# Two decoder layers: four attentions, feed-forward and top-2 mixture of experts

A Trainium2 kernel in raw Bass, and a series of changes to it. Each change is traced through the code, then its result is given.

`attention_part` runs four attention calls for eight batch lanes, the first layer's feed-forward and the router of the second. Its steps are sorted by the times in `AT` and `LAG` and issued on each engine's own queue. Q and K are split into BF16 parts, scores for the row maxima go through the two PSUM banks in `s1`, and `row_max` turns them into `neg_max`. `moe_part` takes 23 slot tiles of 256 rows through expert weights split into high and low parts, with `rows`, `w1`, `w2`, `result` and others double-buffered by tile parity; Pool scatter-adds each `result[i]` into `x_rows`, and a last layer norm writes the output. Order between engines comes from explicit semaphores: compute instructions and `sem_inc` calls raise them by one, each DMA by 16.

## The inputs

The reference program's inputs, by name, type and shape:

~~~text
x: float32 [8, 256, 256]
ctx_1024: float32 [8, 256, 256]
L0_xattn_mmha_wq: float32 [256, 256]
L0_xattn_mmha_wq_b: float32 [256]
L0_xattn_mmha_wk: float32 [256, 256]
L0_xattn_mmha_wk_b: float32 [256]
L0_xattn_mmha_wv: float32 [256, 256]
L0_xattn_mmha_wv_b: float32 [256]
L0_xattn_mmha_wo: float32 [256, 256]
L0_xattn_mmha_wo_b: float32 [256]
L0_xattn_mha_wq: float32 [256, 256]
L0_xattn_mha_wq_b: float32 [256]
L0_xattn_mha_wk: float32 [256, 256]
L0_xattn_mha_wk_b: float32 [256]
L0_xattn_mha_wv: float32 [256, 256]
L0_xattn_mha_wv_b: float32 [256]
L0_xattn_mha_wo: float32 [256, 256]
L0_xattn_mha_wo_b: float32 [256]
L0_xattn_ln1_g: float32 [256]
L0_xattn_ln1_b: float32 [256]
L0_xattn_ln2_g: float32 [256]
L0_xattn_ln2_b: float32 [256]
L0_xattn_ln3_g: float32 [256]
L0_xattn_ln3_b: float32 [256]
L0_xattn_ffn_w1: float32 [256, 1024]
L0_xattn_ffn_b1: float32 [1024]
L0_xattn_ffn_w2: float32 [1024, 256]
L0_xattn_ffn_b2: float32 [256]
L1_xattn_sa_wq: float32 [256, 256]
L1_xattn_sa_bq: float32 [256]
L1_xattn_sa_wk: float32 [256, 256]
L1_xattn_sa_bk: float32 [256]
L1_xattn_sa_wv: float32 [256, 256]
L1_xattn_sa_bv: float32 [256]
L1_xattn_sa_wo: float32 [256, 256]
L1_xattn_sa_bo: float32 [256]
L1_xattn_ca_wq: float32 [256, 256]
L1_xattn_ca_bq: float32 [256]
L1_xattn_ca_wk: float32 [256, 256]
L1_xattn_ca_bk: float32 [256]
L1_xattn_ca_wv: float32 [256, 256]
L1_xattn_ca_bv: float32 [256]
L1_xattn_ca_wo: float32 [256, 256]
L1_xattn_ca_bo: float32 [256]
L1_xattn_ln1_g: float32 [256]
L1_xattn_ln1_b: float32 [256]
L1_xattn_ln2_g: float32 [256]
L1_xattn_ln2_b: float32 [256]
L1_xattn_ln3_g: float32 [256]
L1_xattn_ln3_b: float32 [256]
L1_xattn_router_w: float32 [256, 8]
L1_xattn_router_b: float32 [8]
L1_xattn_e_w1: float32 [8, 256, 1024]
L1_xattn_e_b1: float32 [8, 1024]
L1_xattn_e_w2: float32 [8, 1024, 256]
L1_xattn_e_b2: float32 [8, 256]
~~~

## The kernel

This version passes the check below. Parts that the changes do not touch are left out, as marked.

~~~python
from contextlib import ExitStack
import numpy as np
import concourse.bass as bass
from concourse import mybir
F32 = mybir.dt.float32
F32R = mybir.dt.float32r
BF16 = mybir.dt.bfloat16
U32 = mybir.dt.uint32
I32 = mybir.dt.int32
ALU = mybir.AluOpType
ACT = mybir.ActivationFunctionType
AX_X = mybir.AxisListType.X
P = 128
B, S, D = 8, 256, 256
H, DK = 16, 16
FF, E = 1024, 8
TILES = S // P
KC = D // P
FC = FF // P
HPC = H // KC
CALLS = 4
NCALL = CALLS * B
ALL_TILES = B * TILES
EPS = 1e-5
SCALE = DK ** -0.5
MASKED = -1e30
GROUP = 256
GT = GROUP // P
TOP = 2
REGION = 2 * B * S
EXPERT_TILES = REGION // GROUP
SLOT_TILES = (TOP * B * S + E * (GROUP - 1)) // GROUP
assert SLOT_TILES % 2 == 1
PAIRS = SLOT_TILES // 2
PLACES = SLOT_TILES + 2
X_TILES = E * EXPERT_TILES + 1
MORE = SLOT_TILES - E
TOKEN, EXPERT, SHARE = D, D + 1, D + 2
ROW = D + 3
SCATTERS = 16 * TOP * TILES
FILLED = 16 * E
FFN, FINAL = "ffn", "final"
PARTS = 3
Q_PART_OF_ROWS = (0, 0, 0, 1, 1, 2)
K_PART_OF_ROWS = (0, 1, 2, 0, 1, 0)
PRODUCT_ROWS = len(Q_PART_OF_ROWS) * DK
SHIFT_PARTS = 2
SCORE_ROWS = PRODUCT_ROWS + SHIFT_PARTS
CAUSAL = (True, False, True, False)
PRE, POST = (0, 1, FFN), (3, FINAL)
HALF = H // 2
CONTEXTS = 3
WORK_BANKS = 3
SLOT = 16
WARM = 40
LAG = {"scalar": {"T": 0.1, "q": 1.4, "k": 1.7, "v": 2.0, "out_T": 0.1, "up": 1.4, "head": 0.6, "shift": 0.5, "final_T": 0.5, "out": 1.4, "scale": 2.4},
# ... lines 57 to 59 left out
AT = {"shares": (68.5, 71.5, 74.0, 77.0), "fill": 79.0, "ln": -7.4, "T": -1.9, "q": 0.4, "k": -0.9, "v": 6.4, "bias": 11.7, "context": 8.3, "max": 14.8, "shift": 28.3, "head": 32.8, "weigh0": 43.7,
      "weigh1": 50.0, "turn": 52.5, "out_T": 55.0, "wo": 56.5, "ffn_ln": 59.5, "ffn_T": 62.7, "ffn_bias": 67.4, "up": (68.0, 73.3, 75.1, 76.7),
      "down": (79.0, 81.5), "final_ln": 59.3, "final_T": 64.7, "store": 63.1, "router": 65.5, "rank": 67.7, "scatter": 85.5, "post_ln": -15.3}
PACE = {"max": 0.77, "head": 1.06}
def by_three(lane, stage):
    return stage in POST and lane < B - 1
def plan_norm(at, lane, stage):
    return [(at, kind, lane, stage) for kind in (("ln", "scale", "gain") if by_three(lane, stage) else ("ln", "apply"))]
# ... lines 68 to 94 left out
STEPS = sorted([step for n in range(NCALL) for step in plan_call(n)] + plan_fetches(), key=lambda step: step[0])
def count_steps():
    place, total = {}, {}
    for _, kind, lane, arg in STEPS:
        place[kind, lane, arg] = total.get(kind, 0)
        total[kind] = total.get(kind, 0) + 1
    return place, total
PLACE, TOTAL = count_steps()
USES = {"T": 1, "q": 1, "k": 1, "v": 1, "shift": 1, "turn": 2, "out_T": 1, "wo": 1, "up": 1, "down": 1, "final_T": 1, "router": 1, "rank": 1}
# ... lines 104 to 110 left out
WORK = count_work()
def build(nc, t, out):
    with ExitStack() as ctx:
        def sb(name, shape, dt=F32):
            return ctx.enter_context(nc.sbuf_tensor(name, shape, dt))
        x_rows = nc.dram_tensor("x_rows", [P * ALL_TILES + 2 * GROUP, D], F32).ap()
        slots_x = nc.dram_tensor("slots_x", [X_TILES * GROUP, ROW], F32).ap()
# ... lines 118 to 127 left out
def attention_part(nc, t, x_rows, slots_x, ident, minus_half, eps, w1, w2, b1_expert, tile_expert, tile_source):
    with ExitStack() as ctx:
        def sb(name, shape, dt=F32):
            return ctx.enter_context(nc.sbuf_tensor(name, shape, dt))
        def ring(n, name, shape, dt=F32):
            return [sb(f"{name}{i}", shape, dt) for i in range(n)]
        def psum(name):
            return ctx.enter_context(nc.psum_tensor(name, [P, 512], F32))
        def sem(name):
            return ctx.enter_context(nc.semaphore(name))
# ... lines 138 to 142 left out
        def of_columns(n):
            nonlocal at
            at += n
            return columns[:, at - n:at]
        bq, bk, bv = ([of_columns(KC) for c in range(CALLS)] for _ in range(3))
        b1 = of_columns(FC)
        pre_gain, pre_shift = ({k: of_columns(KC) for k in PRE} for _ in range(2))
        def of_row(i):
            return row[:, i * D:(i + 1) * D]
        bo = {c: of_row(c) for c in range(CALLS)}
        bo[FFN] = of_row(CALLS)
        gain = {k: of_row(CALLS + 1 + i) for i, k in enumerate(POST)}
        shift = {k: of_row(CALLS + 1 + len(POST) + i) for i, k in enumerate(POST)}
        router_b = row[:, (CALLS + 1 + 2 * len(POST)) * D:]
        router_w = sb("router_w", [P, KC, E])
        mask_qk = sb("mask_qk", [P, 2, P])
        x_row = ring(B, "x", [P, TILES, ROW])
        x = [r[:, :, 0:D] for r in x_row]
        cT = ring(CONTEXTS, "cT", [P, KC, S])
        q_stack = ring(3, "q_stack", [P, H, S], BF16)
        k_stack = ring(3, "k_stack", [P, H, S], BF16)
        v = ring(3, "v", [P, TILES, H, 2 * DK])
        h = ring(2, "h", [P, TILES, D])
        hT = ring(2, "hT", [P, KC, S])
        h_of = {FFN: sb("h_ffn", [P, TILES, D])}
# ... lines 168 to 193 left out
        start = sb("start", [P, MORE + 2])
        source_f = sb("source_f", [P, MORE + 2])
        chosen = sb("chosen", [P, TOP, TILES, E])
        both = sb("both", [P, TILES * E], BF16)
        none = sb("none", [P, TILES])
        slot_e = sb("slot_e", [P, TILES, E])
        slot_chosen = sb("slot_chosen", [P, TOP, TILES, E])
        slot_f = sb("slot_f", [P, TOP, TILES])
        neg_max = sb("neg_max", [P, TILES, H])
        neg_max_T = [sb(f"neg_max_T{i}", [H, S], BF16) for i in range(SHIFT_PARTS)]
        probs = ring(H, "probs", [P, TILES * S])
        inv_sum = sb("inv_sum", [P, TILES, H])
        o = sb("o", [P, TILES, D])
        oT = sb("oT", [P, KC, S])
        hidden = sb("hidden", [P, FC, S])
        uses = ("main", FFN, FINAL)
        stats, mean_var, var_eps, rstd, offset = ({k: sb(f"{name}_{k}", [P, TILES] + more) for k in uses} for name, more in (("stats", [6]), ("mean_var", [2]), ("var_eps", []), ("rstd", []), ("offset", [])))
        def use(stage):
            return stage if stage in uses else "main"
# ... lines 213 to 268 left out
        def nth(kind, lane, arg):
            return PLACE[kind, lane, arg] + 1
        def filled(kind, lane, arg, j=0):
            return WORK[kind, lane, arg, j][0] + 1
        def bank(kind, lane, arg, j=0):
            return work[WORK[kind, lane, arg, j][1]]
        def freed(kind, lane, arg, j=0):
            return work_free[WORK[kind, lane, arg, j][1]]
        def wait_past(engine, semaphore, count):
            if count > 0:
                engine.wait_ge(semaphore, count)
        def run(step, lag):
            own = [(when + lag.get(kind, 0), kind, lane, arg) for when, kind, lane, arg in STEPS if kind in step]
            for _, kind, lane, arg in sorted(own, key=lambda one: one[0]):
                step[kind](lane, arg)
        def wait_norm(engine, lane, stage):
            if by_three(lane, stage):
                engine.wait_ge(gained, nth("gain", lane, stage))
            else:
                engine.wait_ge(h_ready, nth("apply", lane, stage))
        def exps_done(n, hd):
            return n * H + hd + 1
        STACKED = 16 * len(Q_PART_OF_ROWS)
        block = ctx.enter_context(nc.Block())
        @block.sync
        def _(sp):
            def load_x(lane):
                sp.dma_start(x[lane], t["x"][lane]).then_inc(x_in[lane], 16)
            def load_qk(c):
                sp.dma_start(w_qk[c % 2][:], t["w_qk"][c]).then_inc(loaded_qk[c], 16)
            def load_vo(c):
                sp.dma_start(w_vo[c % 2][:], t["w_vo"][c]).then_inc(loaded_vo[c], 16)
            def load_context(m):
                sp.dma_start(cT[m % CONTEXTS][:], t["context"][m % B]).then_inc(context_in[m % CONTEXTS], 16)
# ... lines 303 to 333 left out
            def next_context(lane, c):
                sp.wait_ge(work_full, filled("v", lane, c))
                load_context(c // 2 * B + lane + CONTEXTS)
            def stack_rows(stack, part, part_of_rows, i, done):
                for block, p in enumerate(part_of_rows):
                    if p == i:
                        sp.dma_start(stack[block * DK:(block + 1) * DK], part[i][:]).then_inc(done, 16)
# ... lines 341 to 352 left out
            def stack_shift(lane, c):
                buf = (c * B + lane) % 3
                for i in range(SHIFT_PARTS):
                    sp.wait_ge(shift_T_ready[i], nth("shift", lane, c))
                    sp.dma_start(q_stack[buf][PRODUCT_ROWS + i:PRODUCT_ROWS + i + 1], neg_max_T[i][:]).then_inc(shift_stacked[buf], 16)
            def store(lane, _):
                wait_norm(sp, lane, FINAL)
                sp.dma_start(x_rows[0:P * ALL_TILES, :].rearrange("(p m) d -> p m d", p=P)[:, lane * TILES:(lane + 1) * TILES, :], x[lane]).then_inc(stored, 16)
            def fill(lane, _):
                later = lane == B - 2
                sp.wait_ge(counted, 2 if later else 1)
                if later:
                    sp.wait_ge(filled_rows, 16 + FILLED)
                for e in range(E):
                    at = sp.value_load(free_slot[int(later)][0:1, e:e + 1], min_val=0, max_val=E * REGION - 3 * GROUP)
                    if later:
                        sp.dma_start(slots_x[bass.ds(at, GROUP), :].rearrange("(p g) d -> p g d", g=GT), filler[:]).then_inc(filled_rows, 16)
                    else:
                        sp.dma_start(slots_x[bass.ds(at + GROUP, 2 * GROUP), :].rearrange("(r p g) d -> p r g d", r=2, g=GT), filler[:].unsqueeze(1).to_broadcast([P, 2, GT, ROW])).then_inc(filled_rows, 16)
            run({"fetch": fetch, "context": next_context, "q": stack_q, "k": stack_k, "shift": stack_shift, "store": store, "fill": fill}, LAG["sync"])
            sp.wait_ge(filled_rows, 16 + 2 * FILLED)
# ... lines 374 to 377 left out
        def _(pool):
# ... lines 379 to 385 left out
            def inverse_root(lane, stage):
# ... lines 387 to 392 left out
                if by_three(lane, stage):
# ... lines 394 to 396 left out
                    pool.drain()
                    pool.tensor_tensor(offset[k][:], none[:], offset[k][:], ALU.subtract).then_inc(rstd_ready, 1)
                else:
                    pool.tensor_tensor(rstd[k][:], var_eps[k][:], minus_half[:], ALU.pow).then_inc(rstd_ready, 1)
            def gain_and_shift(lane, stage):
                pool.wait_ge(scaled, nth("scale", lane, stage))
                pool.sem_inc(gate, 1)
                pool.tensor_tensor(x[lane][:], x[lane][:], gain[stage].unsqueeze(1).to_broadcast([P, TILES, D]), ALU.mult)
                pool.drain()
                pool.tensor_tensor(x[lane][:], x[lane][:], shift[stage].unsqueeze(1).to_broadcast([P, TILES, D]), ALU.add).then_inc(gained, 1)
            def other_constants():
                pool.memset(mask_qk[:], 0.0)
                pool.memset(filler[:], 0.0)
                pool.iota(iota_s[:], pattern=[[1, MORE + 2]], base=0, channel_multiplier=0, allow_small_or_imprecise_dtypes=True)
                pool.iota(b1_expert[:, :, FC:FC + 1], pattern=[[1, E], [0, 1]], base=0, channel_multiplier=0, allow_small_or_imprecise_dtypes=True)
                for lane in range(B):
                    pool.iota(x_row[lane][:, :, TOKEN:TOKEN + 1].bitcast(U32), pattern=[[1, TILES], [0, 1]], base=lane * TILES, channel_multiplier=ALL_TILES)
                pool.memset(ones[:], 1.0)
                pool.memset(none[:], 0.0)
                pool.iota(iota_e[:], pattern=[[1, E]], base=0, channel_multiplier=0, allow_small_or_imprecise_dtypes=True)
                pool.iota(next_slot[:], pattern=[[REGION, E]], base=0, channel_multiplier=0, allow_small_or_imprecise_dtypes=True)
                for buf in v:
                    pool.memset(buf[:], 1.0)
                pool.drain()
                pool.iota(filler[:, :, TOKEN:TOKEN + 1].bitcast(U32), pattern=[[1, GT], [0, 1]], base=P * ALL_TILES, channel_multiplier=GT)
                pool.affine_select(out=before[:], in_=ones[:], compare_op=ALU.is_gt, fill=0.0, base=0, pattern=[[1, P]], channel_multiplier=-1)
                pool.affine_select(out=mask_qk[:, 1, :], in_=mask_qk[:, 1, :], compare_op=ALU.is_ge, fill=MASKED, base=0, pattern=[[-1, P]], channel_multiplier=1)
                pool.drain()
                pool.sem_inc(consts, 1)
            def add_bias(lane, stage):
                if lane == 0 and stage == 0:
                    pool.wait_ge(loaded_row, 16)
                pool.wait_ge(work_full, filled("T", lane, stage))
                pool.tensor_tensor(x[lane], x[lane], bo[stage].unsqueeze(1).to_broadcast([P, TILES, D]), ALU.add).then_inc(x_biased, 1)
            def split_rest(kind, rest, part, rest_ready, ready):
                def step(lane, c):
                    pool.wait_ge(rest_ready, nth(kind, lane, c))
                    pool.sem_inc(gate, 1)
                    pool.tensor_copy(part[1][:], rest[:]).then_inc(ready[1], 1)
                    pool.drain()
                    pool.tensor_tensor(part[2][:], rest[:], part[1][:], ALU.subtract).then_inc(ready[2], 1)
                return step
            def mask(lane, arg):
# ... lines 440 to 442 left out
                blocks = probs[hd][:].rearrange("p (k s) -> p k s", k=TILES)[:, :, 0:P]
                pool.affine_select(out=blocks, in_=blocks, compare_op=ALU.is_ge, fill=0.0, base=0, pattern=[[0, TILES], [1, P]], channel_multiplier=-1).then_inc(masked, 1)
            def scatter(lane, stage):
                pool.wait_ge(slots_ready, nth("rank", lane, stage))
# ... lines 447 to 450 left out
                for i in range(TILES):
                    for j in range(TOP):
                        pool.indirect_dma_start(slots_x, bass.IndirectOffsetOnAxis(ap=slot_of[:, j, lane * TILES + i:lane * TILES + i + 1], axis=0), x_row[lane][:, i, :], None).then_inc(scattered, 16)
            inverse_root(0, 0)
            pool.wait_ge(h_ready, 1)
# ... lines 456 to 459 left out
        def _(pe):
            pe.wait_ge(consts, 1)
            def idle(turns):
                for _ in range(turns):
                    pe.transpose(pv[:, 0:P], ident[:], ident[:])
            idle(WARM)
            def take(kind, lane, arg, j=0):
                wait_past(pe, freed(kind, lane, arg, j), WORK[kind, lane, arg, j][2])
                return bank(kind, lane, arg, j)
            def transpose_rows(dst, src):
                for k in range(KC):
                    for i in range(TILES):
                        last = pe.transpose(dst[:, k * S + i * P:k * S + (i + 1) * P], src[:, i, k * P:(k + 1) * P], ident[:])
                return last
            def rows_T(lane, stage):
# ... lines 475 to 477 left out
                else:
                    wait_norm(pe, lane, stage)
                    src = x[lane] if stage in POST else h_of.get(stage, h[lane % 2])
                transpose_rows(take("T", lane, stage), src).then_inc(work_full, 1)
            def project(kind, lane, c, w, src):
                dst = take(kind, lane, c)
                for half in range(KC):
# ... lines 485 to 487 left out
            def source_of_keys(lane, c):
                return hT[lane % 2] if CAUSAL[c] else cT[(c // 2 * B + lane) % CONTEXTS]
            def project_q(lane, c):
                if lane == 0:
                    pe.wait_ge(loaded_qk[c], 16)
                pe.wait_ge(hT_ready, nth("T", lane, c))
                project("q", lane, c, w_qk[c % 2][:, 0], hT[lane % 2])
            def project_k(lane, c):
# ... lines 496 to 502 left out
                project("k", lane, c, w_qk[c % 2][:, 1], source_of_keys(lane, c))
            def project_rows(kind, lane, arg, w, src):
                dst = take(kind, lane, arg)
                for i in range(TILES):
# ... lines 507 to 515 left out
            def scores_for_max(lane, arg):
                c, hd = arg
                n = c * B + lane
                if n == 0 and hd == 0:
                    pe.wait_ge(consts, 2)
                if hd == 0:
                    pe.wait_ge(q_stacked[n % 3], STACKED * (n // 3 + 1))
                    pe.wait_ge(k_stacked[n % 3], STACKED * (n // 3 + 1))
                wait_past(pe, s1_free, n * H + hd + 1 - len(s1))
                dst = s1[hd % 2]
                q, k = q_stack[n % 3][0:PRODUCT_ROWS, hd, :], k_stack[n % 3][0:PRODUCT_ROWS, hd, :]
                if CAUSAL[c]:
                    pe.matmul(dst[:, 0:S], q[:, P:S], k, start=True, stop=True)
                    last = pe.matmul(dst[:, S:S + P], q[:, 0:P], k[:, 0:P], start=True, stop=True)
                else:
                    for qt in range(TILES):
                        last = pe.matmul(dst[:, qt * S:(qt + 1) * S], q[:, qt * P:(qt + 1) * P], k, start=True, stop=True)
                last.then_inc(s1_full, 1)
            def shift_T(lane, c):
                pe.wait_ge(maxima_ready, c * B + lane + 1)
                dst = take("shift", lane, c)
                for qt in range(TILES):
                    last = pe.transpose(dst[0:H, qt * P:(qt + 1) * P], neg_max[:, qt, :], ident[:])
# ... lines 539 to 579 left out
            def out_T(lane, c):
                pe.wait_ge(o_ready, nth("turn", lane, c))
                transpose_rows(take("out_T", lane, c), o).then_inc(work_full, 1)
            def out_project(lane, c):
                pe.wait_ge(oT_ready, nth("out_T", lane, c))
                project_rows("wo", lane, c, w_vo[c % 2][:, 1], oT)
            def final_T(lane, stage):
                wait_norm(pe, lane, stage)
                transpose_rows(take("final_T", lane, stage), x[lane]).then_inc(work_full, 1)
# ... lines 589 to 648 left out
            def final_T(lane, stage):
                act.wait_ge(work_full, filled("final_T", lane, stage))
                act.activation(hT_of[FINAL][:].rearrange("p k s -> p (k s)"), bank("final_T", lane, stage)[:], ACT.Copy).then_inc(final_T_ready, 1)
                act.drain()
                act.sem_inc(freed("final_T", lane, stage), 1)
            def first_part(kind, dst, bias, ready, stacked):
                def step(lane, c):
                    n = c * B + lane
                    if n > 0:
                        act.wait_ge(stacked[(n - 1) % 3], STACKED * ((n - 1) // 3 + 1))
                    act.wait_ge(work_full, filled(kind, lane, c))
                    for half in range(KC):
                        last = act.activation(dst[:, half, :], bank(kind, lane, c)[:, half * S:(half + 1) * S], ACT.Identity, bias=bias[c][:, half:half + 1])
                    last.then_inc(ready, 1)
                return step
            def ones_rows(i):
                act.activation(k_stack[i][PRODUCT_ROWS:SCORE_ROWS].rearrange("p h s -> p (h s)"), ident[PRODUCT_ROWS:SCORE_ROWS, 0:1].to_broadcast([SHIFT_PARTS, H * S]), ACT.Identity, bias=1.0).then_inc(ones_made, 1)
            def shift_T(lane, c):
                act.wait_ge(work_full, filled("shift", lane, c))
                act.activation(neg_max_T[0][:], bank("shift", lane, c)[0:H, 0:S], ACT.Copy).then_inc(shift_T_ready[0], 1)
# ... lines 669 to 677 left out
            def copy_out(lane, arg):
                c, half = arg
                n = c * B + lane
                act.wait_ge(weighed, 2 * n + half + 1)
                act.activation(u[n % 2][:, 2 * half:2 * half + 2, :].rearrange("p g s -> p (g s)"), pv[:], ACT.Copy).then_inc(u_ready, 1)
# ... lines 683 to 705 left out
            def share(lane, i):
                if i in (0, 2):
                    act.wait_ge(gaps_ready, 2 * lane + i // 2 + 1)
                    src = gap[:].rearrange("p t e -> p (t e)") if i == 0 else ratio[:]
                    act.activation(src, src, ACT.Exp).then_inc(exps_ready, 1)
# ... lines 711 to 715 left out
        def _(dve):
# ... lines 717 to 746 left out
                def step(lane, c):
                    if lane == 0 and c == 0 and kind == "q":
                        dve.wait_ge(loaded_columns, 16)
                    dve.wait_ge(first_ready, nth(kind, lane, c))
                    for half in range(KC):
                        dve.scalar_tensor_tensor(out=dst[:, half, :], in0=bank(kind, lane, c)[:, half * S:(half + 1) * S], scalar=bias[c][:, half:half + 1],
                                                 in1=first[:, half, :], op0=ALU.add, op1=ALU.subtract)
                    dve.drain()
                    dve.sem_inc(ready, 1)
                    dve.sem_inc(freed(kind, lane, c), 1)
                return step
            def row_max(lane, arg):
                c, hd = arg
                n = c * B + lane
                dve.wait_ge(s1_full, n * H + hd + 1)
                src = s1[hd % 2]
                if CAUSAL[c]:
                    dve.tensor_tensor_reduce(src[:, 0:S], src[:, 0:S], mask_qk[:].rearrange("p b s -> p (b s)"), -1.0, -MASKED, ALU.add, ALU.min, neg_max[:, 1, hd:hd + 1])
                    dve.tensor_tensor_reduce(src[:, S:S + P], src[:, S:S + P], mask_qk[:, 1, :], -1.0, -MASKED, ALU.add, ALU.min, neg_max[:, 0, hd:hd + 1]).then_inc(s1_free, 1)
                else:
                    dve.tensor_reduce(neg_max[:, :, hd], src[:].rearrange("p (t s) -> p t s", t=TILES), AX_X, ALU.max, negate=True).then_inc(s1_free, 1)
                if hd == H - 1:
                    dve.drain()
                    dve.sem_inc(maxima_ready, 1)
            def rest_of_shift(lane, c):
                dve.wait_ge(shift_T_ready[0], nth("shift", lane, c))
                dve.tensor_tensor(neg_max_T[1][:], bank("shift", lane, c)[0:H, 0:S], neg_max_T[0][:], ALU.subtract).then_inc(shift_T_ready[1], 1)
                dve.drain()
                dve.sem_inc(freed("shift", lane, c), 1)
            def normalise(lane, c):
                for qt in range(TILES):
                    dve.wait_ge(work_full, filled("turn", lane, c, qt))
                    src = bank("turn", lane, c, qt)[:].rearrange("p (h e) -> p h e", e=2 * DK)
                    dve.reciprocal(inv_sum[:, qt, :], src[:, :, DK])
                    dve.drain()
                    dve.tensor_tensor(o[:, qt, :].rearrange("p (h d) -> p h d", d=DK), src[:, :, 0:DK],
                                      inv_sum[:, qt, :].unsqueeze(2).to_broadcast([P, H, DK]), ALU.mult).then_inc(freed("turn", lane, c, qt), 1)
                dve.drain()
                dve.sem_inc(o_ready, 1)
            def attended(lane, c):
                dve.wait_ge(work_full, filled("wo", lane, c))
                dve.wait_ge(x_biased, nth("bias", lane, c))
                dve.tensor_tensor(x[lane], x[lane], bank("wo", lane, c)[:].rearrange("p (t d) -> p t d", t=TILES), ALU.add).then_inc(freed("wo", lane, c), 1)
                dve.drain()
            def fed_forward(lane, i):
                dve.wait_ge(work_full, filled("down", lane, i))
                dve.wait_ge(x_biased, nth("bias", lane, FFN))
                dve.tensor_tensor(x[lane][:, i, :], x[lane][:, i, :], bank("down", lane, i)[:, 0:D], ALU.add).then_inc(x_ready, 1)
                dve.drain()
                dve.sem_inc(freed("down", lane, i), 1)
            def choose(lane, stage):
                dve.wait_ge(work_full, filled("router", lane, stage))
                src = bank("router", lane, stage)[:, 0:TILES * E].rearrange("p (t e) -> p t e", e=E)
                dve.tensor_tensor(logits[:], src, router_b.unsqueeze(1).to_broadcast([P, TILES, E]), ALU.add).then_inc(freed("router", lane, stage), 1)
                dve.drain()
                ordered = top[:]
# ... lines 803 to 810 left out
                dve.drain()
                dve.tensor_tensor(both[:].rearrange("p (t e) -> p t e", e=E), chosen[:, 0], chosen[:, 1], ALU.add).then_inc(both_ready, 1)
                dve.tensor_tensor(gap[:], ordered, top[:, :, 0:1].to_broadcast([P, TILES, E]), ALU.subtract).then_inc(gaps_ready, 1)
                dve.tensor_copy(x_row[lane][:, :, EXPERT], index[:, :, 0])
            def share(lane, i):
                if i == 1:
# ... lines 817 to 820 left out
                    dve.drain()
                    dve.scalar_tensor_tensor(out=ratio[:], in0=gap[:, :, 1], scalar=-1.0, in1=total[:], op0=ALU.add, op1=ALU.mult).then_inc(gaps_ready, 1)
                elif i == 3:
                    dve.wait_ge(exps_ready, 2 * lane + 2)
# ... lines 825 to 827 left out
            def then(_):
                dve.drain()
# ... lines 830 to 872 left out
            def others(step):
                return lambda lane, stage: step(lane, stage) if (lane, stage) != (0, 0) else None
# ... lines 875 to 879 left out
def moe_part(nc, t, out, x_rows, slots_x, ident, minus_half, eps, w1_first, w2_first, b1, tile_expert, tile_source):
    with ExitStack() as ctx:
        def sb(name, shape, dt=F32):
            return ctx.enter_context(nc.sbuf_tensor(name, shape, dt))
        def two(name, shape, dt=F32):
            return [sb(f"{name}{i}", shape, dt) for i in range(2)]
        def sem(name):
            return ctx.enter_context(nc.semaphore(name))
# ... lines 888 to 894 left out
        b2_e = two("e_b2_", [P, D])
        rows = two("rows", [P, GT, D])
        about = two("about", [P, GT, ROW - D])
        rows_hi, rows_lo = two("rows_hi", [P, KC, GROUP], F32R), two("rows_lo", [P, KC, GROUP], F32R)
        hidden = sb("e_hidden", [P, FC, GROUP])
        hidden_hi, hidden_lo = two("e_hidden_hi", [P, FC, GROUP], F32R), two("e_hidden_lo", [P, FC, GROUP], F32R)
        result = two("result", [P, GT, D])
        token = two("token", [P, GT], U32)
        chosen = two("e_chosen", [P, GT])
        share, less = two("share", [P, GT]), two("e_less", [P, GT])
        z = [sb(f"z{b}", [P, TILES, D]) for b in range(B)]
        stats = [sb(f"e_stats{b}", [P, TILES, 6]) for b in range(B)]
        mean_var = sb("e_mean_var", [P, ALL_TILES, 2])
        var_eps, rstd, offset = (sb(name, [P, ALL_TILES]) for name in ("e_var_eps", "e_rstd", "e_offset"))
        bank = [ctx.enter_context(nc.psum_tensor(f"moe{i}", [P, 512], F32)) for i in range(8)]
        up_bank, down_bank, turn_bank = bank[0:4], bank[4:6], bank[6:8]
        x_tiles = slots_x.rearrange("(s g p) d -> p (s g) d", p=P, g=GT)
        x_by_element = x_rows[0:P * ALL_TILES, :].rearrange("(p m) d -> p m d", p=P)
        gate = sem("gate")
# ... lines 914 to 940 left out
        QUARTERS = FC // 2
        ADDED = 16 * GT
        last_tile = SLOT_TILES - 1
        GAIN_BY_DVE = (3, 6)
        block = ctx.enter_context(nc.Block())
        @block.sync
        def _(sp):
            def expert(s):
                return sp.value_load(tile_expert[0:1, bass.ds(s, 1)], min_val=0, max_val=E - 1)
            def source(s):
                return sp.value_load(tile_source[0:1, bass.ds(s, 1)], min_val=0, max_val=E * EXPERT_TILES)
            def fetch_first(e, i):
                sp.dma_start(w1[i][:], t["expert_w1"][:, bass.ds(e * KC, KC), :]).then_inc(w1_loaded[i], 16)
            def fetch_second(e, i):
                sp.dma_start(w2[i][:], t["expert_w2"][:, bass.ds(e * FC, FC), :]).then_inc(w2_loaded[i], 16)
            def fetch_bias(e, i):
                sp.dma_start(b2_e[i][:].unsqueeze(1), t["expert_b2"][bass.ds(e, 1), :].partition_broadcast(P)).then_inc(b2_loaded[i], 16)
            def fetch_rows(at, i):
                sp.dma_start(rows[i][:], x_tiles[:, bass.ds(at * GT, GT), 0:D]).then_inc(rows_loaded[i], 16)
            def fetch_about(at, i):
                sp.dma_start(about[i][:], x_tiles[:, bass.ds(at * GT, GT), D:ROW]).then_inc(about_loaded[i], 16)
            def fetch_first_bias(e, i):
                sp.dma_start(b1_e[i][:].unsqueeze(1), b1[:, bass.ds(e, 1), :]).then_inc(b1_loaded[i], 16)
            fetch_rows(0, 0)
            fetch_first(1, 1)
            fetch_first_bias(0, 0)
            fetch_rows(EXPERT_TILES, 1)
            fetch_first_bias(1, 1)
            fetch_about(0, 0)
            fetch_about(EXPERT_TILES, 1)
            fetch_second(1, 1)
            fetch_bias(0, 0)
            fetch_bias(1, 1)
            def step(n, i, e, at):
                sp.wait_ge(rows_T_full, n + 1)
                fetch_rows(at, i)
                sp.wait_ge(w1_lo_ready, (n + 1) * QUARTERS)
                fetch_first(e, i)
                sp.wait_ge(w2_lo_ready, (n + 1) * QUARTERS)
                fetch_second(e, i)
                sp.wait_ge(row_data_ready, n + 1)
                fetch_about(at, i)
                sp.wait_ge(hidden_ready, (n + 1) * QUARTERS)
                fetch_first_bias(e, i)
            step(0, 0, 2, 2 * EXPERT_TILES)
            with sp.Fori(0, PAIRS) as j:
                for i in (1, 0):
                    n = j * 2 + 2 - i
                    e, next_e, at = expert(n + 2), expert(n + 1), source(n + 2)
                    step(n, i, e, at)
                    sp.wait_ge(result_ready, n)
                    fetch_bias(next_e, 1 - i)
            for i in range(2):
# ... lines 994 to 997 left out
                sp.wait_ge(about_loaded[i], 16 * (PAIRS + 2 - i))
                sp.wait_ge(b1_loaded[i], 16 * (PAIRS + 2 - i))
            sp.dma_start(gain[:], t["end_gain"].partition_broadcast(P)).then_inc(norm_loaded, 16)
            sp.dma_start(shift[:], t["end_shift"].partition_broadcast(P)).then_inc(norm_loaded, 16)
            for i in range(2):
                sp.wait_ge(added[i], ADDED * (PAIRS + 2 - i))
            for b in range(B):
                sp.dma_start(z[b][:], x_by_element[:, b * TILES:(b + 1) * TILES, :]).then_inc(z_loaded[b], 16)
            out_rows = out.rearrange("b (t p) d -> p (b t) d", p=P)
            for b in range(B):
                sp.wait_ge(y_ready, b + 1)
                sp.dma_start(out_rows[:, b * TILES:(b + 1) * TILES, :], z[b][:]).then_inc(y_out, 16)
            sp.wait_ge(norm_loaded, 16 * 2)
            sp.wait_ge(y_out, 16 * B)
        @block.gpsimd
        def _(pool):
            def second_high(i, nth):
                pool.wait_ge(w2_loaded[i], 16 * nth)
                pool.sem_inc(gate, 1)
                for q in range(QUARTERS):
                    pool.tensor_copy(w2_hi[i][:, 2 * q:2 * q + 2, :], w2[i][:, 2 * q:2 * q + 2, :]).then_inc(w2_hi_ready, 1)
            def row_data(i, nth):
                pool.wait_ge(about_loaded[i], 16 * nth)
                pool.wait_ge(b1_loaded[i], 16 * nth)
                pool.wait_ge(added[i], ADDED * nth)
                pool.sem_inc(gate, 1)
                pool.tensor_copy(token[i][:], about[i][:, :, 0].bitcast(U32))
# ... lines 1025 to 1028 left out
                pool.drain()
                pool.tensor_tensor(share[i][:], chosen[i][:], about[i][:, :, 2], ALU.add).then_inc(row_data_ready, 1)
            def add_rows(n, i, nth):
                pool.wait_ge(result_ready, n + 1)
                pool.sem_inc(gate, 1)
                pool.tensor_tensor(result[i][:], result[i][:], share[i][:].unsqueeze(2).to_broadcast([P, GT, D]), ALU.mult)
                pool.drain()
                pool.wait_ge(added[1 - i], ADDED * nth)
                pool.sem_inc(gate, 1)
                for m in range(GT):
                    pool.indirect_dma_start(x_rows, bass.IndirectOffsetOnAxis(ap=token[i][:, m:m + 1], axis=0), result[i][:, m, :], None, compute_op=ALU.add).then_inc(added[i], 16)
            for q in range(QUARTERS):
                pool.tensor_copy(w2_hi[0][:, 2 * q:2 * q + 2, :], w2[0][:, 2 * q:2 * q + 2, :]).then_inc(w2_hi_ready, 1)
            for i in range(2):
                pool.memset(result[i][:], 0.0)
                pool.iota(token[i][:], pattern=[[1, GT]], base=P * ALL_TILES + i * GROUP, channel_multiplier=GT)
            pool.drain()
            pool.sem_inc(gate, 1)
            for i in range(2):
                for m in range(GT):
                    pool.indirect_dma_start(x_rows, bass.IndirectOffsetOnAxis(ap=token[i][:, m:m + 1], axis=0), result[i][:, m, :], None).then_inc(added[i], 16)
            row_data(0, 1)
            with pool.Fori(0, PAIRS) as j:
                for i in (1, 0):
                    n = j * 2 + 2 - i
                    pool.wait_ge(up_full, n * QUARTERS + 1)
                    second_high(i, j + 1)
                    row_data(i, j + 2 - i)
                    add_rows(n - 1, 1 - i, j + 2 - i)
            add_rows(last_tile, 0, PAIRS + 1)
            def inverse_root(pair):
                both = slice(pair * 2 * TILES, (pair + 1) * 2 * TILES)
                pool.wait_ge(var_ready, pair + 1)
                pool.tensor_tensor(rstd[:, both], var_eps[:, both], minus_half[:, 0:1].to_broadcast([P, 2 * TILES]), ALU.pow).then_inc(rstd_ready, 1)
            def gain_of(b):
                pool.wait_ge(normal_ready, b + 1)
                pool.tensor_tensor(z[b][:], z[b][:], gain[:].unsqueeze(1).to_broadcast([P, TILES, D]), ALU.mult).then_inc(gained, 1)
            pool.wait_ge(norm_loaded, 16 * 2)
            inverse_root(0)
            inverse_root(1)
# ... lines 1069 to 1077 left out
        def _(pe):
# ... lines 1079 to 1084 left out
            def pair_products(dst, lhs, rhs, first, end):
                for m, (a, b) in enumerate(((0, 0), (1, 0), (0, 1))):
                    last = pe.matmul(dst, lhs[a], rhs[b], start=first and m == 0, stop=end and m == 2)
                return last
            def up(n, i, quarters=range(QUARTERS)):
                if quarters[0] == 0:
                    pe.wait_ge(rows_lo_ready, n + 1)
                for q in quarters:
                    pe.wait_ge(w1_lo_ready, n * QUARTERS + q + 1)
                    if not isinstance(n, int):
                        pe.wait_ge(hidden_ready, (n - 1) * QUARTERS + q + 1)
# ... lines 1096 to 1122 left out
        def _(act):
# ... lines 1124 to 1128 left out
            def rows_high(n, i):
                act.wait_ge(rows_T_full, n + 1)
                act.activation(rows_hi[i][:].rearrange("p k g -> p (k g)"), turn_bank[i][:], ACT.Copy).then_inc(rows_hi_ready, 1)
            def step(n, i, nth, quarters=range(QUARTERS)):
                if quarters[0] == 0:
                    act.wait_ge(b1_loaded[i], 16 * nth)
                for q in quarters:
                    first_high(1 - i, nth, q)
                    if not isinstance(n, int):
                        act.wait_ge(hidden_lo_ready, (n - 1) * QUARTERS + q + 1)
                    act.wait_ge(up_full, n * QUARTERS + q + 1)
                    for m in range(2):
                        f = 2 * q + m
                        last = act.activation(hidden[:, f, :], up_bank[q][:, m * GROUP:(m + 1) * GROUP], ACT.Gelu, bias=b1_e[i][:, f:f + 1])
                    last.then_inc(hidden_ready, 1)
                    act.drain()
                    act.activation(hidden_hi[i][:, 2 * q:2 * q + 2, :], hidden[:, 2 * q:2 * q + 2, :], ACT.Copy).then_inc(hidden_hi_ready, 1)
# ... lines 1146 to 1163 left out
        def _(dve):
            def first_low(s, i, q):
                dve.wait_ge(w1_hi_ready, s * QUARTERS + q + 1)
                cols = slice(q * 2 * P, (q + 1) * 2 * P)
                dve.tensor_tensor(w1_lo[i][:, :, cols], w1[i][:, :, cols], w1_hi[i][:, :, cols].bitcast(F32), ALU.subtract).then_inc(w1_lo_ready, 1)
            def second_low(s, i, q):
                dve.wait_ge(w2_hi_ready, s * QUARTERS + q + 1)
                dve.tensor_tensor(w2_lo[i][:, 2 * q:2 * q + 2, :], w2[i][:, 2 * q:2 * q + 2, :], w2_hi[i][:, 2 * q:2 * q + 2, :].bitcast(F32), ALU.subtract).then_inc(w2_lo_ready, 1)
            def rows_low(n, i):
                dve.wait_ge(rows_hi_ready, n + 1)
                dve.tensor_tensor(rows_lo[i][:].rearrange("p k g -> p (k g)"), turn_bank[i][:], rows_hi[i][:].bitcast(F32).rearrange("p k g -> p (k g)"), ALU.subtract).then_inc(rows_lo_ready, 1)
            def hidden_low(n, i, q):
                dve.wait_ge(hidden_hi_ready, n * QUARTERS + q + 1)
                dve.tensor_tensor(hidden_lo[i][:, 2 * q:2 * q + 2, :], hidden[:, 2 * q:2 * q + 2, :], hidden_hi[i][:, 2 * q:2 * q + 2, :].bitcast(F32), ALU.subtract).then_inc(hidden_lo_ready, 1)
            def add_bias(n, i, nth):
                dve.wait_ge(b2_loaded[i], 16 * nth)
                dve.wait_ge(added[i], ADDED * nth)
                dve.wait_ge(down_full, n + 1)
                dve.tensor_tensor(result[i][:], down_bank[i][:].rearrange("p (g d) -> p g d", g=GT), b2_e[i][:].unsqueeze(1).to_broadcast([P, GT, D]), ALU.add).then_inc(result_ready, 1)
            for q in range(QUARTERS):
                first_low(0, 0, q)
            rows_low(0, 0)
            for q in range(QUARTERS):
                first_low(1, 1, q)
                hidden_low(0, 0, q)
                if q == 1:
# ... lines 1190 to 1210 left out
            def variances(pair):
# ... lines 1212 to 1214 left out
                dve.drain()
                dve.tensor_scalar(var_eps[:, both], mean_var[:, both, 1], EPS, None, ALU.add).then_inc(var_ready, 1)
            def offset_of(pair):
                both = slice(pair * 2 * TILES, (pair + 1) * 2 * TILES)
                dve.wait_ge(rstd_ready, pair + 1)
                dve.scalar_tensor_tensor(out=offset[:, both], in0=mean_var[:, both, 0], scalar=-1.0, in1=rstd[:, both], op0=ALU.mult, op1=ALU.mult).then_inc(offset_ready, 1)
            def gain_of(b):
                dve.wait_ge(normal_ready, b + 1)
                dve.tensor_tensor(z[b][:], z[b][:], gain[:].unsqueeze(1).to_broadcast([P, TILES, D]), ALU.mult)
                dve.drain()
            def shift_of(b):
                if b in GAIN_BY_DVE:
                    gain_of(b)
                else:
                    dve.wait_ge(gained, b + 1 - sum(other < b for other in GAIN_BY_DVE))
                dve.tensor_tensor(z[b][:], z[b][:], shift[:].unsqueeze(1).to_broadcast([P, TILES, D]), ALU.add).then_inc(y_ready, 1)
            dve.wait_ge(norm_loaded, 16 * 2)
            for pair in range(B // 2):
                variances(pair)
# ... lines 1234 to 1239 left out
_OUT = ((B, S, D), "float32")
ATTENTION = [("L0_xattn_mmha_w{}", "L0_xattn_mmha_w{}_b"), ("L0_xattn_mha_w{}", "L0_xattn_mha_w{}_b"),
             ("L1_xattn_sa_w{}", "L1_xattn_sa_b{}"), ("L1_xattn_ca_w{}", "L1_xattn_ca_b{}")]
PRE_NORMS = ["L0_xattn_ln1", "L0_xattn_ln2", "L0_xattn_ln3"]
POST_NORMS = ["L1_xattn_ln1", "L1_xattn_ln2"]
def packed(a):
    def by_rows(w):
        return w.reshape(-1, P, w.shape[-1]).transpose(1, 0, 2)
    def by_heads(w):
        return by_rows(w).reshape(P, KC, HPC, KC, DK).transpose(0, 1, 3, 4, 2).reshape(P, KC, D)
    def column(v):
        return v.reshape(-1, P).T
    def column_by_heads(v):
        return v.reshape(HPC, KC, DK).transpose(1, 2, 0).reshape(KC, P).T
# ... lines 1254 to 1271 left out
def kernel(**inputs):
# ... lines 1273 to 1276 left out
    for name, value in packed({name: np.asarray(value) for name, value in inputs.items()}).items():
        a = np.ascontiguousarray(value)
        arrays[f"in_{name}"] = a
        tensors[name] = nc.dram_tensor(f"in_{name}", a.shape, mybir.dt.from_np(a.dtype), kind="ExternalInput").ap()
    out = nc.dram_tensor("out_0", _OUT[0], F32, kind="ExternalOutput").ap()
# ... lines 1282 to 1285 left out
~~~

## The check

Each version is built for the chip and then run in the instruction-level simulator with its race detector on. The run must end, and the outputs must be finite and agree with the reference within bounds. A version can fail by a data race (a PSUM bank conflict among them), a semaphore race, a deadlock, NaN or inf, wrong values, a read of memory that it has not written, or a refusal by the build. The simulator fills memory that was never written with NaN and refuses most reads of bytes that still belong to an earlier tile.

## Change 1, to the kernel above

~~~diff
--- before.py
+++ after.py
@@ -155,7 +155,8 @@
         shift = {k: of_row(CALLS + 1 + len(POST) + i) for i, k in enumerate(POST)}
         router_b = row[:, (CALLS + 1 + 2 * len(POST)) * D:]
         router_w = sb("router_w", [P, KC, E])
-        mask_qk = sb("mask_qk", [P, 2, P])
+        ident_b = sb("ident_b", [P, P], BF16)
+        mask_qk = sb("mask_qk", [P, 2, P], BF16)
         x_row = ring(B, "x", [P, TILES, ROW])
         x = [r[:, :, 0:D] for r in x_row]
         cT = ring(CONTEXTS, "cT", [P, KC, S])
@@ -200,6 +201,7 @@
         slot_chosen = sb("slot_chosen", [P, TOP, TILES, E])
         slot_f = sb("slot_f", [P, TOP, TILES])
         neg_max = sb("neg_max", [P, TILES, H])
+        neg_blocks = sb("neg_blocks", [P, 3, H])
         neg_max_T = [sb(f"neg_max_T{i}", [H, S], BF16) for i in range(SHIFT_PARTS)]
         probs = ring(H, "probs", [P, TILES * S])
         inv_sum = sb("inv_sum", [P, TILES, H])
@@ -406,6 +408,7 @@
                 pool.tensor_tensor(x[lane][:], x[lane][:], shift[stage].unsqueeze(1).to_broadcast([P, TILES, D]), ALU.add).then_inc(gained, 1)
             def other_constants():
                 pool.memset(mask_qk[:], 0.0)
+                pool.memset(ident_b[:], 0.0)
                 pool.memset(filler[:], 0.0)
                 pool.iota(iota_s[:], pattern=[[1, MORE + 2]], base=0, channel_multiplier=0, allow_small_or_imprecise_dtypes=True)
                 pool.iota(b1_expert[:, :, FC:FC + 1], pattern=[[1, E], [0, 1]], base=0, channel_multiplier=0, allow_small_or_imprecise_dtypes=True)
~~~

The change makes `mask_qk` BF16, allocates two new buffers, `ident_b` and `neg_blocks`, and has `other_constants` zero `ident_b`. Two things are to be checked: whether `row_max` still gets the right masked maxima when `tensor_tensor_reduce` reads a BF16 `mask_qk` beside the fp32 scores in `s1`, and whether the SBUF tensors of `attention_part` still fit with `ident_b` and `neg_blocks` added.

`tensor_tensor_reduce` takes `src` from an fp32 PSUM bank and `mask_qk` from SBUF. The Trainium skill's VectorE page gives fp32 internal compute, and `rest_of_shift` already subtracts the BF16 `neg_max_T[0]` from an fp32 bank. Plane 0 holds 0.0, exact in BF16. Plane 1 holds 0.0 where the row is at or past the column and `MASKED` elsewhere; BF16 has fp32's exponent range, so -1e30 stays finite and rounds by well under one percent. Scaled by -1.0, a masked entry is near 1e30 and loses under `ALU.min`, since every row keeps its diagonal. The memset, `pool.drain()`, select, drain and `consts` sequence is untouched. The maxima are right.

Per partition, `mask_qk` shrinks from 2 × 128 × 4 = 1024 bytes to 512. `ident_b` takes 128 × 2 = 256 bytes and `neg_blocks` takes 3 × 16 × 4 = 192. The three come to 960 bytes, 64 fewer than before, and each is a multiple of 32. Both new names have no reader, and the memset of `ident_b` runs ahead of the existing drain. The tensors fit.

Verdict: it passes the check.

Result: the version passed the check.

## Change 2, on top of change 1

~~~diff
--- before.py
+++ after.py
@@ -421,9 +421,10 @@
                 for buf in v:
                     pool.memset(buf[:], 1.0)
                 pool.drain()
+                pool.affine_select(out=ident_b[:], in_=ident_b[:], compare_op=ALU.not_equal, fill=1.0, base=0, pattern=[[-1, P]], channel_multiplier=1)
                 pool.iota(filler[:, :, TOKEN:TOKEN + 1].bitcast(U32), pattern=[[1, GT], [0, 1]], base=P * ALL_TILES, channel_multiplier=GT)
                 pool.affine_select(out=before[:], in_=ones[:], compare_op=ALU.is_gt, fill=0.0, base=0, pattern=[[1, P]], channel_multiplier=-1)
-                pool.affine_select(out=mask_qk[:, 1, :], in_=mask_qk[:, 1, :], compare_op=ALU.is_ge, fill=MASKED, base=0, pattern=[[-1, P]], channel_multiplier=1)
+                pool.affine_select(out=mask_qk[:], in_=mask_qk[:], compare_op=ALU.is_ge, fill=MASKED, base=0, pattern=[[0, 2], [-1, P]], channel_multiplier=1)
                 pool.drain()
                 pool.sem_inc(consts, 1)
             def add_bias(lane, stage):
@@ -528,8 +529,9 @@
                 dst = s1[hd % 2]
                 q, k = q_stack[n % 3][0:PRODUCT_ROWS, hd, :], k_stack[n % 3][0:PRODUCT_ROWS, hd, :]
                 if CAUSAL[c]:
-                    pe.matmul(dst[:, 0:S], q[:, P:S], k, start=True, stop=True)
-                    last = pe.matmul(dst[:, S:S + P], q[:, 0:P], k[:, 0:P], start=True, stop=True)
+                    pe.matmul(dst[:, P:3 * P], ident_b[:], mask_qk[:].rearrange("p b s -> p (b s)"), start=True, stop=False)
+                    pe.matmul(dst[:, 0:S], q[:, P:S], k, start=False, stop=True, skip_group_check=True)
+                    last = pe.matmul(dst[:, S:S + P], q[:, 0:P], k[:, 0:P], start=False, stop=True)
                 else:
                     for qt in range(TILES):
                         last = pe.matmul(dst[:, qt * S:(qt + 1) * S], q[:, qt * P:(qt + 1) * P], k, start=True, stop=True)
@@ -764,12 +766,15 @@
                 dve.wait_ge(s1_full, n * H + hd + 1)
                 src = s1[hd % 2]
                 if CAUSAL[c]:
-                    dve.tensor_tensor_reduce(src[:, 0:S], src[:, 0:S], mask_qk[:].rearrange("p b s -> p (b s)"), -1.0, -MASKED, ALU.add, ALU.min, neg_max[:, 1, hd:hd + 1])
-                    dve.tensor_tensor_reduce(src[:, S:S + P], src[:, S:S + P], mask_qk[:, 1, :], -1.0, -MASKED, ALU.add, ALU.min, neg_max[:, 0, hd:hd + 1]).then_inc(s1_free, 1)
+                    dve.tensor_reduce(neg_blocks[:, :, hd], src[:, 0:3 * P].rearrange("p (b s) -> p b s", b=3), AX_X, ALU.max, negate=True).then_inc(s1_free, 1)
                 else:
                     dve.tensor_reduce(neg_max[:, :, hd], src[:].rearrange("p (t s) -> p t s", t=TILES), AX_X, ALU.max, negate=True).then_inc(s1_free, 1)
                 if hd == H - 1:
                     dve.drain()
+                    if CAUSAL[c]:
+                        dve.tensor_copy(neg_max[:, 0, :], neg_blocks[:, 2, :])
+                        dve.tensor_tensor(neg_max[:, 1, :], neg_blocks[:, 0, :], neg_blocks[:, 1, :], ALU.min)
+                        dve.drain()
                     dve.sem_inc(maxima_ready, 1)
             def rest_of_shift(lane, c):
                 dve.wait_ge(shift_T_ready[0], nth("shift", lane, c))
@@ -904,6 +909,7 @@
         result = two("result", [P, GT, D])
         token = two("token", [P, GT], U32)
         chosen = two("e_chosen", [P, GT])
+        none = sb("e_none", [P, GT])
         share, less = two("share", [P, GT]), two("e_less", [P, GT])
         z = [sb(f"z{b}", [P, TILES, D]) for b in range(B)]
         stats = [sb(f"e_stats{b}", [P, TILES, 6]) for b in range(B)]
@@ -1042,6 +1048,7 @@
                     pool.indirect_dma_start(x_rows, bass.IndirectOffsetOnAxis(ap=token[i][:, m:m + 1], axis=0), result[i][:, m, :], None, compute_op=ALU.add).then_inc(added[i], 16)
             for q in range(QUARTERS):
                 pool.tensor_copy(w2_hi[0][:, 2 * q:2 * q + 2, :], w2[0][:, 2 * q:2 * q + 2, :]).then_inc(w2_hi_ready, 1)
+            pool.memset(none[:], 0.0)
             for i in range(2):
                 pool.memset(result[i][:], 0.0)
                 pool.iota(token[i][:], pattern=[[1, GT]], base=P * ALL_TILES + i * GROUP, channel_multiplier=GT)
@@ -1180,7 +1187,6 @@
                 dve.tensor_tensor(hidden_lo[i][:, 2 * q:2 * q + 2, :], hidden[:, 2 * q:2 * q + 2, :], hidden_hi[i][:, 2 * q:2 * q + 2, :].bitcast(F32), ALU.subtract).then_inc(hidden_lo_ready, 1)
             def add_bias(n, i, nth):
                 dve.wait_ge(b2_loaded[i], 16 * nth)
-                dve.wait_ge(added[i], ADDED * nth)
                 dve.wait_ge(down_full, n + 1)
                 dve.tensor_tensor(result[i][:], down_bank[i][:].rearrange("p (g d) -> p g d", g=GT), b2_e[i][:].unsqueeze(1).to_broadcast([P, GT, D]), ALU.add).then_inc(result_ready, 1)
             for q in range(QUARTERS):
~~~

The change moves causal masking into a PE matmul with block maxima in `neg_blocks`, adds a zeroed buffer `e_none`, and removes the `added[i]` wait from `add_bias`. Two things are to be checked: whether another semaphore chain completes the memset and DMA reads of `result[i]` before `add_bias` writes it, and whether both `mask_qk` planes line up with the diagonal blocks in `dst[:, P:3 * P]`.

`pool.memset(result[i][:], 0.0)`, a drain and two plain scatters per buffer bring `added[i]` to 32. Each later tile on a buffer adds `ADDED` = 32. Buffer 0 serves the even ones of 23 tiles, so tile 20 takes `added[0]` from 352 to 384 and tile 22 writes `result[0]` next.

On Pool, `add_rows(20, 0, 11)` issues those scatters in tile 21's trip. Next come `second_high(0, 11)`, then `row_data(0, 12)`, the first wait for 384. `add_bias` for tile 22 is left with `b2_loaded[0]` at 192, a load issued in SP's trip for tile 21, and `down_full` at 23, whose weights come from that `second_high`. Both chains reach back only to Pool's waits for 352. The scatters' issue is ordered, their completion is not, so the DVE write races with the read of `result[0]`. The 8-byte `e_none` adds no semaphore.

The mask planes do line up: `pattern=[[0, 2], [-1, P]]` gives both the same triangle, and columns 128 to 255 and 256 to 383 are the diagonal blocks of queries 128 to 255 and 0 to 127.

Verdict: it fails with a data race.

Result: the version failed with a data race.

~~~text
RaceCondition: Single-core race (core 0)
WRITE(result0) without proper synchronization with prior op READ(result0) that updates added0 to 368, but this WRITE only waited on added0 >= 352. The prior op is SDMA packets on SWDGE queue 0 (qPoolDynamic) engines 0,1,2,3,4,5,6,7,8,9,10,11,12,13,14,15 (#76 on engine 0).
Prior Instruction I-15222 :  PL DMACopy out=[dt.float32@x_rows_set:[[256, 2560], [1, 256]]] in=[dt.float32@result0_set:[[512, 128], [1, 256]], dt.uint32@token0_set:[[2, 128], [1, 1]], R[Pool_last_index_15220]] queue=qPoolDynamic mode=Copy oob_is_err=True cce_op=AluOpType.add single_packet=False ant_dge_precooked=False  update:S[added0]+=16
[cut]
~~~

## Change 3, on top of change 1

~~~diff
--- before.py
+++ after.py
@@ -421,9 +421,10 @@
                 for buf in v:
                     pool.memset(buf[:], 1.0)
                 pool.drain()
+                pool.affine_select(out=ident_b[:], in_=ident_b[:], compare_op=ALU.not_equal, fill=1.0, base=0, pattern=[[-1, P]], channel_multiplier=1)
                 pool.iota(filler[:, :, TOKEN:TOKEN + 1].bitcast(U32), pattern=[[1, GT], [0, 1]], base=P * ALL_TILES, channel_multiplier=GT)
                 pool.affine_select(out=before[:], in_=ones[:], compare_op=ALU.is_gt, fill=0.0, base=0, pattern=[[1, P]], channel_multiplier=-1)
-                pool.affine_select(out=mask_qk[:, 1, :], in_=mask_qk[:, 1, :], compare_op=ALU.is_ge, fill=MASKED, base=0, pattern=[[-1, P]], channel_multiplier=1)
+                pool.affine_select(out=mask_qk[:], in_=mask_qk[:], compare_op=ALU.is_ge, fill=MASKED, base=0, pattern=[[0, 2], [-1, P]], channel_multiplier=1)
                 pool.drain()
                 pool.sem_inc(consts, 1)
             def add_bias(lane, stage):
@@ -528,8 +529,9 @@
                 dst = s1[hd % 2]
                 q, k = q_stack[n % 3][0:PRODUCT_ROWS, hd, :], k_stack[n % 3][0:PRODUCT_ROWS, hd, :]
                 if CAUSAL[c]:
-                    pe.matmul(dst[:, 0:S], q[:, P:S], k, start=True, stop=True)
-                    last = pe.matmul(dst[:, S:S + P], q[:, 0:P], k[:, 0:P], start=True, stop=True)
+                    pe.matmul(dst[:, P:3 * P], ident_b[:], mask_qk[:].rearrange("p b s -> p (b s)"), start=True, stop=False)
+                    pe.matmul(dst[:, 0:S], q[:, P:S], k, start=False, stop=True, skip_group_check=True)
+                    last = pe.matmul(dst[:, S:S + P], q[:, 0:P], k[:, 0:P], start=False, stop=True)
                 else:
                     for qt in range(TILES):
                         last = pe.matmul(dst[:, qt * S:(qt + 1) * S], q[:, qt * P:(qt + 1) * P], k, start=True, stop=True)
@@ -764,12 +766,15 @@
                 dve.wait_ge(s1_full, n * H + hd + 1)
                 src = s1[hd % 2]
                 if CAUSAL[c]:
-                    dve.tensor_tensor_reduce(src[:, 0:S], src[:, 0:S], mask_qk[:].rearrange("p b s -> p (b s)"), -1.0, -MASKED, ALU.add, ALU.min, neg_max[:, 1, hd:hd + 1])
-                    dve.tensor_tensor_reduce(src[:, S:S + P], src[:, S:S + P], mask_qk[:, 1, :], -1.0, -MASKED, ALU.add, ALU.min, neg_max[:, 0, hd:hd + 1]).then_inc(s1_free, 1)
+                    dve.tensor_reduce(neg_blocks[:, :, hd], src[:, 0:3 * P].rearrange("p (b s) -> p b s", b=3), AX_X, ALU.max, negate=True).then_inc(s1_free, 1)
                 else:
                     dve.tensor_reduce(neg_max[:, :, hd], src[:].rearrange("p (t s) -> p t s", t=TILES), AX_X, ALU.max, negate=True).then_inc(s1_free, 1)
                 if hd == H - 1:
                     dve.drain()
+                    if CAUSAL[c]:
+                        dve.tensor_copy(neg_max[:, 0, :], neg_blocks[:, 2, :])
+                        dve.tensor_tensor(neg_max[:, 1, :], neg_blocks[:, 0, :], neg_blocks[:, 1, :], ALU.min)
+                        dve.drain()
                     dve.sem_inc(maxima_ready, 1)
             def rest_of_shift(lane, c):
                 dve.wait_ge(shift_T_ready[0], nth("shift", lane, c))
~~~

The change writes the causal mask into `s1` by a matmul of `ident_b` and `mask_qk`, and takes row maxima per block through `neg_blocks`. Two things are to be checked: whether the one `start=True` matmul leaves `dst[:, 0:P]` to be overwritten and `dst[:, P:3 * P]` to be accumulated, and whether `neg_max` holds the combined `neg_blocks` of all heads before `maxima_ready` rises.

`psum` makes `[P, 512]` fp32 tensors, and `row_max` views `src` as 2 × 256 columns: one 2 KiB bank. The first matmul writes all 128 partitions, and by the Trainium skill's PSUM page its `start=True` clears the whole bank's bits and sets those of columns 128 to 383. PE matmuls complete in program order. The second then overwrites columns 0 to 127 and adds onto 128 to 255; the third adds onto 256 to 383. `ident_b` is 1.0 where row equals column, so the first product is `mask_qk` itself, whose two equal triangles fall on the two diagonal blocks. The mask is placed rightly.

Each head fills one column of the three `neg_blocks` planes, and its `tensor_reduce` raises `s1_free` once. After head 15 a drain precedes the combination: plane 2, queries 0 to 127, is copied, and planes 0 and 1, queries 128 to 255, meet under `ALU.min`, which on negated maxima gives the larger maximum, negated. A second drain precedes `dve.sem_inc(maxima_ready, 1)`, so all 16 heads are complete when `shift_T` reads.

Verdict: it passes the check.

Result: the version passed the check.
